# A change to a kernel

A Trainium2 kernel in Tile for eight cores. Each change is traced through the code before it is run; then its result is given, and at the end why.

## The inputs

From the reference program:

~~~python
kernel_name = 'mk_recurrent_d1_jaxref_r8_7eb575'
~~~

The reference program's inputs, by name, type and shape, before any split over the cores:

~~~text
L0_attn_x: bfloat16 [32, 256, 128]
L0_attn_W_q: bfloat16 [128, 128]
L0_attn_b_q: bfloat16 [128]
L0_attn_W_k: bfloat16 [128, 128]
L0_attn_b_k: bfloat16 [128]
L0_attn_W_v: bfloat16 [128, 128]
L0_attn_b_v: bfloat16 [128]
L0_attn_W_o: bfloat16 [128, 128]
L0_attn_b_o: bfloat16 [128]
L0_attn_rel_k_table: bfloat16 [5, 8]
L0_attn_rel_v_table: bfloat16 [5, 8]
L0_ffn_gate_w: bfloat16 [128, 8]
L0_ffn_gate_b: bfloat16 [8]
L0_ffn_w1: bfloat16 [8, 128, 512]
L0_ffn_b1: bfloat16 [8, 512]
L0_ffn_w2: bfloat16 [8, 512, 128]
L0_ffn_b2: bfloat16 [8, 128]
~~~

## The kernel

This version passes the check below.

~~~python
import math
import concourse.bass as bass
import concourse.tile as tile
from concourse import mybir
from concourse.libnrt import PhysicalAddress, get_dma_mask_from_physical, logical_to_physical_core_id
BF = mybir.dt.bfloat16
F32 = mybir.dt.float32
I32 = mybir.dt.int32
U32 = mybir.dt.uint32
ALU = mybir.AluOpType
ACT = mybir.ActivationFunctionType
AX = mybir.AxisListType
B, S, E, H, D = 4, 256, 128, 16, 8
NT = 8
FF, NE = 512, 8
NBLK = 23
NSLOT = NBLK * 128
ROW = 130
WROW = 1028
NEG = -30000.0
SC = 1.0 / math.sqrt(8.0)
def input_shard_spec():
    return {"L0_attn_x": (("core_a", "core_b", "hbm"), None, None)}
def kernel(tc, ins, outs):
    nc = tc.nc
    out = outs[0]
    x = ins["L0_attn_x"]
    V, A, G, T, SY = nc.vector, nc.scalar, nc.gpsimd, nc.tensor, nc.sync
    with (
        tc.sbuf_pool(name="const", bufs=1) as cp,
        tc.sbuf_pool(name="work", bufs=1) as wp,
        tc.sbuf_pool(name="rot", bufs=2) as rp,
        tc.sbuf_pool(name="hid", bufs=6) as hr,
        tc.psum_pool(name="psum", bufs=8) as pp,
        tc.tile_pool(name="dram", bufs=1, space=bass.MemoryType.DRAM) as dp,
    ):
        PS = lambda shape, dt=F32: pp.tile(shape, dt, name="ps")
        sp_order = tc.manual_schedule(engines={mybir.EngineType.SP})
        sp_order.__enter__()
        xt = wp.tile([128, NT, 128], BF, name="xt")
        xv = x[:, :, :].rearrange("b (n p) e -> p (b n) e", p=128)
        SY.dma_start(xt[:, 0:4, :], xv[:, 0:4, :])
        A.dma_start(xt[:, 4:8, :], xv[:, 4:8, :])
        wq = cp.tile([128, 128], BF, name="wq")
        wk = cp.tile([128, 128], BF, name="wk")
        wv = cp.tile([128, 128], BF, name="wv")
        wo = cp.tile([128, 128], BF, name="wo")
        gw = cp.tile([128, NE], BF, name="gw")
        rows = cp.tile([2, 128], BF, name="rows")
        relkT = cp.tile([8, 5], BF, name="relkT")
        relv = cp.tile([128, 5, 8], BF, name="relv")
        bvb = cp.tile([128, 128], BF, name="bvb")
        gbb = cp.tile([128, NE], BF, name="gbb")
        bob = cp.tile([128, 128], BF, name="bob")
        b2 = cp.tile([NE, 128], BF, name="b2")
        SY.dma_start(gw[:], ins["L0_ffn_gate_w"][:, :])
        A.dma_start(gbb[:], ins["L0_ffn_gate_b"][:].partition_broadcast(128))
        SY.dma_start(wq[:], ins["L0_attn_W_q"][:, :])
        A.dma_start(wk[:], ins["L0_attn_W_k"][:, :])
        SY.dma_start(rows[0:1, :], ins["L0_attn_b_q"][:].unsqueeze(0))
        SY.dma_start(rows[1:2, :], ins["L0_attn_b_k"][:].unsqueeze(0))
        SY.dma_start(relkT[:], ins["L0_attn_rel_k_table"][:, :].rearrange("r d -> d r"), allow_slow_non_contiguous=True)
        ident = cp.tile([128, 128], BF, name="ident")
        G.memset(ident[:], 1.0)
        G.affine_select(ident[:], ident[:], pattern=[[1, 128]], compare_op=ALU.is_equal, fill=0.0, base=0, channel_multiplier=-1)
        summ = cp.tile([128, 16], BF, name="summ")
        G.memset(summ[:], 1.0)
        G.affine_select(summ[:], summ[:], pattern=[[-8, 16]], compare_op=ALU.is_ge, fill=0.0, base=0, channel_multiplier=1)
        G.affine_select(summ[:], summ[:], pattern=[[8, 16]], compare_op=ALU.is_ge, fill=0.0, base=7, channel_multiplier=-1)
        seld = cp.tile([8, 16, 8], BF, name="seld")
        G.memset(seld[:], 1.0)
        G.affine_select(seld[:], seld[:], pattern=[[0, 16], [-1, 8]], compare_op=ALU.is_equal, fill=0.0, base=0, channel_multiplier=1)
        xg = dp.tile([NSLOT, ROW], BF, name="xg")
        yd = dp.tile([2048 + NSLOT, 128], BF, name="yd")
        gx = wp.tile([128, NBLK, ROW], BF, name="gx")
        wb = wp.tile([128, NBLK, WROW], BF, name="wb")
        wall = cp.tile([128, NE, WROW], BF, name="wall")
        fid = cp.tile([128, NBLK], I32, name="fid")
        G.iota(fid[:], pattern=[[1, NBLK]], base=2048, channel_multiplier=NBLK)
        G.memset(gx[:].bitcast(I32)[:, :, 0:64], 0)
        G.tensor_copy(gx[:].bitcast(I32)[:, :, 64], fid[:])
        ones = cp.tile([128, 128], BF, name="ones")
        V.memset(ones[:], 1.0)
        mean1 = cp.tile([128, 128], BF, name="mean1")
        V.memset(mean1[:], 1.0 / 128.0)
        CA = cp.tile([128, 1156], BF, name="CA")
        CB = cp.tile([128, 1156], BF, name="CB")
        cview = lambda a: (
            a[:, 0:512].rearrange("p (k c) -> p k c", c=128),
            a[:, 512:640],
            a[:, 640:772].rearrange("p (h c) -> p h c", c=33),
            a[:, 772:1156].rearrange("p (h c) -> p h c", c=96),
        )
        dview = lambda a: (
            a[:, 0:512].rearrange("p (j k) -> p j k", k=128),
            a[:, 512:1024].rearrange("p (j k) -> p j k", k=128),
            a[:, 1024:1156].rearrange("p (h c) -> p h c", c=33),
        )
        ek, bk, tm, bm = cview(CA[0:32, :])
        sd, sj, ts = dview(CB[0:32, :])
        V.memset(CA[0:32, 0:640], 1.0)
        V.memset(CA[0:32, 640:1156], 0.0)
        G.affine_select(ek, ek, pattern=[[-32, 4], [1, 128]], compare_op=ALU.is_equal, fill=0.0, base=0, channel_multiplier=-1)
        G.affine_select(tm, tm, pattern=[[0, 4], [-1, 33]], compare_op=ALU.is_ge, fill=NEG, base=-1, channel_multiplier=1)
        G.affine_select(bm, bm, pattern=[[0, 4], [-1, 96]], compare_op=ALU.is_ge, fill=NEG, base=-1, channel_multiplier=32)
        G.affine_select(bk, bk, pattern=[[1, 128]], compare_op=ALU.is_ge, fill=0.0, base=0, channel_multiplier=-32)
        G.affine_select(bk, bk, pattern=[[-1, 128]], compare_op=ALU.is_ge, fill=0.0, base=31, channel_multiplier=32)
        iota8i = cp.tile([128, 8], I32, name="iota8i")
        G.iota(iota8i[:], pattern=[[1, 8]], base=0, channel_multiplier=0)
        iota8 = cp.tile([128, 8], F32, name="iota8")
        G.tensor_copy(iota8[:], iota8i[:])
        thr = cp.tile([128, 8], F32, name="thr")
        G.tensor_scalar(thr[:], iota8[:], 128.0, None, ALU.mult)
        iotabi = cp.tile([1, NBLK], I32, name="iotabi")
        G.iota(iotabi[:], pattern=[[1, NBLK]], base=0, channel_multiplier=0)
        iotab = cp.tile([1, NBLK], F32, name="iotab")
        G.tensor_copy(iotab[:], iotabi[:])
        upper = cp.tile([128, 128], BF, name="upper")
        G.memset(upper[:], 1.0)
        G.affine_select(upper[:], upper[:], pattern=[[1, 128]], compare_op=ALU.is_gt, fill=0.0, base=0, channel_multiplier=-1)
        ltri = cp.tile([128, 8, 8], F32, name="ltri")
        G.memset(ltri[:], 1.0)
        G.affine_select(ltri[:], ltri[:], pattern=[[1, 8], [-1, 8]], compare_op=ALU.is_gt, fill=0.0, base=0, channel_multiplier=0)
        ids = cp.tile([128, NT, 2], I32, name="ids")
        G.iota(ids[:], pattern=[[128, NT], [1024, 2]], base=0, channel_multiplier=1)
        xr = wp.tile([128, NT, 2, ROW], BF, name="xr")
        G.tensor_copy(xr[:].bitcast(I32)[:, :, :, 64], ids[:])
        b1t = cp.tile([128, NE, 4], BF, name="b1t")
        SY.dma_start(xg[:, :].rearrange("(p j) w -> p j w", p=128), gx[:])
        SY.dma_start(wv[:], ins["L0_attn_W_v"][:, :])
        SY.dma_start(relv[:], ins["L0_attn_rel_v_table"][:, :].partition_broadcast(128))
        SY.dma_start(bvb[:], ins["L0_attn_b_v"][:].partition_broadcast(128))
        for r in range(1, 4):
            SY.dma_start(CA[32 * r : 32 * r + 32, :], CA[0:32, :])
        SY.dma_start(wall[:, :, 0:512], ins["L0_ffn_w1"][:, :, :].rearrange("e h f -> h e f"))
        SY.dma_start(b1t[:], ins["L0_ffn_b1"][:, :].rearrange("e (p c) -> p e c", c=4))
        SY.dma_start(wall[:, :, 512:1024], ins["L0_ffn_w2"][:, :, :].rearrange("e (p c) h -> p e (c h)", c=4))
        G.tensor_scalar(wall[:, :, 1024:1028], b1t[:], -1.0, None, ALU.mult)
        st = wp.tile([128, NT, 6], F32, name="st")
        mv = wp.tile([128, NT, 2], F32, name="mv")
        for n in range(NT):
            V.bn_stats(st[:, n, :], xt[:, n, :])
        for n in range(NT):
            V.bn_aggr(mv[:, n, :], st[:, n, :])
        rstd = wp.tile([128, NT], F32, name="rstd")
        nmr = wp.tile([128, NT], F32, name="nmr")
        ve = wp.tile([128, NT], F32, name="ve")
        half = cp.tile([128, NT], F32, name="half")
        V.memset(half[:], -0.5)
        V.tensor_scalar(ve[:], mv[:, :, 1], 1e-5, None, ALU.add)
        G.tensor_tensor(rstd[:], ve[:], half[:], ALU.pow)
        blk = cp.tile([32, 128], BF, name="blk")
        G.memset(blk[:], 1.0)
        G.affine_select(blk[:], blk[:], pattern=[[1, 128]], compare_op=ALU.is_ge, fill=0.0, base=96, channel_multiplier=-32)
        G.affine_select(blk[:], blk[:], pattern=[[-1, 128]], compare_op=ALU.is_ge, fill=0.0, base=-65, channel_multiplier=32)
        G.affine_select(blk[:], blk[:], pattern=[[1, 128]], compare_op=ALU.is_ge, fill=0.0, base=-32, channel_multiplier=0)
        G.memset(sj, 1.0)
        G.affine_select(sj, sj, pattern=[[-1, 4], [0, 128]], compare_op=ALU.is_equal, fill=0.0, base=0, channel_multiplier=1)
        G.memset(ts, 0.0)
        G.affine_select(ts, ts, pattern=[[0, 4], [1, 33]], compare_op=ALU.is_ge, fill=NEG, base=-2, channel_multiplier=-1)
        G.tensor_tensor(sd, sj, blk[:].unsqueeze(1).to_broadcast([32, 4, 128]), ALU.add)
        EK, BK, TM, BM = cview(CA[:])
        SD, SJ, TS = dview(CB[:])
        mng = wp.tile([128, NT, 4, 32], BF, name="mng")
        G.memset(mng[:], 0.0)
        G.affine_select(mng[:, :, :, 4:7], mng[:, :, :, 4:7], pattern=[[0, NT], [0, 4], [-32, 3]], compare_op=ALU.is_ge, fill=NEG, base=-32, channel_multiplier=1)
        for r in range(1, 4):
            SY.dma_start(CB[32 * r : 32 * r + 32, :], CB[0:32, :])
        SY.dma_start(wo[:], ins["L0_attn_W_o"][:, :])
        SY.dma_start(bob[:], ins["L0_attn_b_o"][:].partition_broadcast(128))
        SY.dma_start(b2[:], ins["L0_ffn_b2"][:, :])
        hm = cp.tile([128, 4], F32, name="hm")
        V.tensor_reduce(hm[:], summ[:].rearrange("p (r j) -> p j r", j=4), axis=AX.X, op=ALU.add)
        bps = PS([128, 2], BF)
        T.transpose(bps[:], rows[:], ident[0:2, 0:2])
        bT = cp.tile([128, 2], F32, name="bT")
        V.tensor_copy(bT[:], bps[:])
        bqs = cp.tile([128, 1], F32, name="bqs")
        V.tensor_scalar(bqs[:], bT[:, 0:1], SC, None, ALU.mult)
        rps = PS([128, 5])
        T.matmul(rps[:], seld[:].rearrange("a h d -> a (h d)"), relkT[:], start=True, stop=True)
        rk = cp.tile([128, 5], F32, name="rk")
        V.tensor_copy(rk[:], rps[:])
        rkd = cp.tile([128, 2], F32, name="rkd")
        V.tensor_scalar(rkd[:, 0:1], rk[:, 2:3], rk[:, 0:1], None, ALU.subtract)
        V.tensor_scalar(rkd[:, 1:2], rk[:, 1:2], rk[:, 0:1], None, ALU.subtract)
        xT = wp.tile([128, NT * 128], BF, name="xT")
        xnTp = wp.tile([128, 2 + NT * 128], BF, name="xnTp")
        V.memset(xnTp[:, 0:2], 0.0)
        xnT = xnTp[:, 2:]
        pst = PS([128, 1024], BF)
        for n in range(NT):
            T.transpose(pst[:, n * 128 : (n + 1) * 128], xt[:, n, :], ident[:])
        A.copy(xT[:], pst[:])
        xn = xr[:, :, 0, 0:128]
        V.scalar_tensor_tensor(nmr[:], mv[:, :, 0], -1.0, rstd[:], ALU.mult, ALU.mult)
        for n in range(NT):
            if n % 4 < 2:
                V.tensor_scalar(xn[:, n, :], xt[:, n, :], mv[:, n, 0:1], rstd[:, n : n + 1], ALU.subtract, ALU.mult)
            else:
                A.activation(xn[:, n, :], xt[:, n, :], ACT.Identity, bias=nmr[:, n : n + 1], scale=rstd[:, n : n + 1])
        for c in range(2):
            pst2 = PS([128, 512], BF)
            for n in range(4):
                T.transpose(pst2[:, n * 128 : (n + 1) * 128], xn[:, 4 * c + n, :], ident[:])
            V.tensor_copy(xnT[:, c * 512 : (c + 1) * 512], pst2[:])
        V.tensor_copy(xr[:, :, 1, 0:128], xn)
        gps = PS([128, 72])
        T.matmul(gps[:, 64:72], ones[:], gw[:], start=True, stop=True)
        for n in range(NT):
            T.matmul(gps[:, n * 8 : n * 8 + 8], xT[:, n * 128 : (n + 1) * 128], gw[:], start=True, stop=True)
        gsb = wp.tile([128, 72], F32, name="gsb")
        V.tensor_copy(gsb[:], gps[:])
        lg = wp.tile([128, NT, 8], F32, name="lg")
        mx8 = wp.tile([128, NT, 8], F32, name="mx8")
        gm = wp.tile([128, NT, 8], F32, name="gm")
        V.tensor_tensor(gm[:], gsb[:, 64:72].unsqueeze(1).to_broadcast([128, NT, 8]), mv[:, :, 0:1].to_broadcast([128, NT, 8]), ALU.mult)
        V.tensor_tensor(lg[:], gsb[:, 0:64].rearrange("p (n e) -> p n e", e=8), gm[:], ALU.subtract)
        V.tensor_tensor(lg[:], lg[:], rstd[:].unsqueeze(2).to_broadcast([128, NT, 8]), ALU.mult)
        V.tensor_tensor(lg[:], lg[:], gbb[:].unsqueeze(1).to_broadcast([128, NT, 8]), ALU.add)
        ix8 = wp.tile([128, NT, 8], U32, name="ix8")
        for n in range(NT):
            V.max(mx8[:, n, :], lg[:, n, :])
            V.max_index(ix8[:, n, :], mx8[:, n, :], lg[:, n, :])
        ixf = wp.tile([128, NT, 2], F32, name="ixf")
        V.tensor_copy(ixf[:], ix8[:, :, 0:2])
        oh = wp.tile([128, NT, 2, 8], F32, name="oh")
        V.tensor_tensor(oh[:], iota8[:].unsqueeze(1).unsqueeze(1).to_broadcast([128, NT, 2, 8]), ixf[:].unsqueeze(3).to_broadcast([128, NT, 2, 8]), ALU.is_equal)
        mskb = wp.tile([128, NT, 8], BF, name="mskb")
        V.tensor_tensor(mskb[:], oh[:, :, 0, :], oh[:, :, 1, :], ALU.add)
        rkp = PS([128, 9, 8])
        T.matmul(rkp[:, 0:8, :], upper[:], mskb[:], start=True, stop=False, skip_group_check=True)
        for n in range(NT):
            T.matmul(rkp[:, n + 1 : 9, :], ones[:], mskb[:, n : n + 1, :].to_broadcast([128, 8 - n, 8]), start=False, stop=True, skip_group_check=True)
        cmp = wp.tile([128, 8, 8], F32, name="cmp")
        nb = wp.tile([128, 8], F32, name="nb")
        V.tensor_tensor(cmp[:], rkp[:, 8, :].unsqueeze(2).to_broadcast([128, 8, 8]), thr[:].unsqueeze(1).to_broadcast([128, 8, 8]), ALU.is_gt)
        V.tensor_reduce(nb[:], cmp[:], axis=AX.X, op=ALU.add)
        cm2 = wp.tile([128, 8, 8], F32, name="cm2")
        bb = wp.tile([128, 8], F32, name="bb")
        V.tensor_tensor(cm2[:], nb[:].unsqueeze(1).to_broadcast([128, 8, 8]), ltri[:], ALU.mult)
        V.tensor_reduce(bb[:], cm2[:], axis=AX.X, op=ALU.add)
        pos = wp.tile([128, NT, 8], F32, name="pos")
        V.scalar_tensor_tensor(pos[:], bb[:].unsqueeze(1).to_broadcast([128, NT, 8]), 128.0, rkp[:, 0:8, :], ALU.mult, ALU.add)
        V.tensor_tensor(oh[:], oh[:], pos[:].unsqueeze(2).to_broadcast([128, NT, 2, 8]), ALU.mult)
        posk = wp.tile([128, NT, 2], F32, name="posk")
        V.tensor_reduce(posk[:], oh[:], axis=AX.X, op=ALU.add)
        slot = wp.tile([128, NT, 2], U32, name="slot")
        V.tensor_copy(slot[:], posk[:])
        bend = wp.tile([1, 8], F32, name="bend")
        V.tensor_tensor(bend[:], bb[0:1, :], nb[0:1, :], ALU.add)
        cm3 = wp.tile([1, NBLK, 8], F32, name="cm3")
        V.tensor_tensor(cm3[:], iotab[:].unsqueeze(2).to_broadcast([1, NBLK, 8]), bend[:].unsqueeze(1).to_broadcast([1, NBLK, 8]), ALU.is_ge)
        ebf = wp.tile([1, NBLK], F32, name="ebf")
        V.tensor_reduce(ebf[:], cm3[:], axis=AX.X, op=ALU.add)
        ebi = wp.tile([1, NBLK], I32, name="ebi")
        V.tensor_scalar(ebi[:], ebf[:], 7.0, None, ALU.min)
        for n in range(NT):
            for k in range(2):
                i_ = G.indirect_dma_start(out=xg[:, :], out_offset=bass.IndirectOffsetOnAxis(ap=slot[:, n, k : k + 1], axis=0), in_=xr[:, n, k, :], in_offset=None)
                tc.declare_no_dep(i_.ins, group="xg", reason="rows are distinct")
                tc.add_to_no_dep_group("xg", i_.ins)
        gxd = xg[:, :].rearrange("(j p) w -> p j w", p=128)
        GR = [(0, 4), (4, 8), (8, 16), (16, 23)]
        for j in range(NBLK):
            if j == 10:
                for a, b in GR:
                    SY.dma_start(gx[:, a:b, :], gxd[:, a:b, :])
            e = SY.value_load(ebi[0:1, j : j + 1], min_val=0, max_val=NE - 1)
            SY.dma_start(wb[:, j, :], wall[:, bass.ds(e, 1), :].rearrange("p a w -> p (a w)"))
        QT = wp.tile([128, 1024], BF, name="QT")
        KT = wp.tile([128, 1024], BF, name="KT")
        Qm = wp.tile([128, 4, 1024], BF, name="Qm")
        for c in range(2):
            sl = slice(c * 512, (c + 1) * 512)
            qp, kp = PS([128, 512]), PS([128, 512])
            T.matmul(qp[:], wq[:], xnT[:, sl], start=True, stop=True)
            T.matmul(kp[:], wk[:], xnT[:, sl], start=True, stop=True)
            A.activation(QT[:, sl], qp[:], ACT.Identity, bias=bqs[:], scale=SC)
            A.activation(KT[:, sl], kp[:], ACT.Identity, bias=bT[:, 1:2], scale=1.0)
            for j in range(4):
                V.tensor_scalar(Qm[:, j, sl], QT[:, sl], hm[:, j : j + 1], None, ALU.mult)
        prd = wp.tile([128, 2, 1024], BF, name="prd")
        bsc = wp.tile([128, NT, 2, 16], F32, name="bsc")
        bvr = cp.tile([128, 3, 128], BF, name="bvr")
        for i in range(3):
            G.tensor_tensor(
                bvr[:, i, :].rearrange("p (h d) -> p h d", d=8),
                bvb[:].rearrange("p (h d) -> p h d", d=8),
                relv[:, i, :].unsqueeze(1).to_broadcast([128, 16, 8]),
                ALU.add,
            )
        Vx = wp.tile([128, 3, NT, 16, 9], BF, name="Vx")
        V.memset(Vx[:, :, :, :, 8:9], 1.0)
        def values():
            for i in (2, 1, 0):
                for hf in range(2):
                    vp = PS([128, 4, 128])
                    T.matmul(vp[:], mean1[:], bvr[:, i : i + 1, :].to_broadcast([128, 4, 128]), start=True, stop=False, skip_group_check=True)
                    for n in range(4):
                        o = 2 + (4 * hf + n) * 128 - (1 if i == 1 else 0)
                        T.matmul(vp[:, n, :], xnTp[:, o : o + 128], wv[:], start=False, stop=True, skip_group_check=True)
                    A.copy(Vx[:, i, 4 * hf : 4 * hf + 4, :, 0:8], vp[:].rearrange("p n (h d) -> p n h d", d=8))
        def bands():
            V.memset(prd[:, 1, 0:1], 0.0)
            V.scalar_tensor_tensor(prd[:, 0, :], KT[:], rkd[:, 0:1], QT[:], ALU.add, ALU.mult)
            V.scalar_tensor_tensor(prd[:, 1, 1:1024], KT[:, 0:1023], rkd[:, 1:2], QT[:, 1:1024], ALU.add, ALU.mult)
            bnp = PS([128, NT, 2, 16])
            for n in range(NT):
                for i in range(2):
                    T.matmul(bnp[:, n, i, :], prd[:, i, n * 128 : (n + 1) * 128], summ[:], start=True, stop=True)
            V.tensor_copy(bsc[:], bnp[:])
            for n in range(0, NT, 2):
                V.memset(bsc[0:1, n, 1, :], NEG)
        mxr = wp.tile([128, NT, 16], F32, name="mxr")
        mT = wp.tile([128, 1024], BF, name="mT")
        bs2 = wp.tile([128, NT, 2, 16], F32, name="bs2")
        be = wp.tile([128, NT, 2, 16], BF, name="be")
        zz = wp.tile([128, 2, NT, 16, 9], BF, name="zz")
        RG = lambda r: slice(32 * r, 32 * r + 32)
        MORD = [(1, 0, 0), (1, 1, 0), (1, 2, 0), (1, 3, 0), (1, 0, 1), (1, 1, 1), (1, 2, 1), (1, 3, 1), (0, 0, 0), (0, 1, 0), (0, 2, 0), (0, 3, 0)]
        EORD = [(w, (r + 2) % 4, p) for w, r, p in MORD]
        def mtile(b, wide, r, jp):
            sp = PS([128, 512])
            rs, ops, c0 = RG(r), [], b * 256
            if wide:
                v, nh, j0, q0, w, d0 = sp[:].rearrange("p (j c) -> p j c", c=256), 2, 2 * jp, c0 + 128, 256, 128
            else:
                v, nh, j0, q0, w, d0 = sp[:].rearrange("p (j c) -> p j c", c=128), 4, 0, c0, 128, 0
            for jj in range(nh):
                ops.append((v[:, jj, :], Qm[rs, j0 + jj, q0 : q0 + 128], KT[rs, c0 : c0 + w]))
            ops.append((v[:, :, d0 + 32 : d0 + 128], BK[rs, :], BM[rs, 0:nh, :]))
            for kk in range(4):
                lo = 1 if (kk == 0 and not wide) else 0
                ops.append((v[:, :, d0 + 32 * kk - 1 + lo : d0 + 32 * kk + 32], EK[rs, kk, :], TM[rs, 0:nh, lo:33]))
            def fin():
                h0 = 4 * r + j0
                V.tensor_reduce(mxr[:, 2 * b + wide, h0 : h0 + nh], v, axis=AX.X, op=ALU.max)
            return ops, fin
        def etile(b, P0, P1, wide, r, jp):
            sp = PS([128, 512])
            rs, ops, c0 = RG(r), [], b * 256
            if wide:
                nh, j0 = 2, 2 * jp
                v = sp[:].rearrange("p (j c) -> p j c", c=256)
                for jj in range(2):
                    ops.append((v[:, jj, :], KT[rs, c0 : c0 + 128], Qm[rs, j0 + jj, c0 : c0 + 256]))
                for jj in range(2):
                    ops.append((v[:, jj, 0:128], SD[rs, j0 + jj, :], mT[rs, c0 : c0 + 128]))
                    ops.append((v[:, jj, 128:256], SJ[rs, j0 + jj, :], mT[rs, c0 + 128 : c0 + 256]))
            else:
                nh, j0 = 4, 0
                v = sp[:].rearrange("p (j c) -> p j c", c=128)
                for j in range(4):
                    ops.append((v[:, j, :], KT[rs, c0 + 128 : c0 + 256], Qm[rs, j, c0 + 128 : c0 + 256]))
                for j in range(4):
                    ops.append((v[:, j, :], SD[rs, j, :], mT[rs, c0 + 128 : c0 + 256]))
            for kk in range(4):
                w = 32 if (kk == 3 and not wide) else 33
                ops.append((v[:, :, 32 * kk : 32 * kk + w], EK[rs, kk, :], TS[rs, 0:nh, 0:w]))
            def fin():
                h0 = 4 * r + j0
                A.activation((P0 if wide else P1)[:, h0 : h0 + nh, :], v, ACT.Exp)
            return ops, fin
        def emit(tiles):
            lists = [t[0] for t in tiles]
            for i in range(max(len(l) for l in lists)):
                for l in lists:
                    if i < len(l):
                        o, lh, rh = l[i]
                        T.matmul(o, lh, rh, start=i == 0, stop=i == len(l) - 1, skip_group_check=True)
            for t in tiles:
                t[1]()
        def after_max(b):
            n0 = 2 * b
            for i in range(2):
                V.tensor_tensor(mxr[:, n0 : n0 + 2, :], mxr[:, n0 : n0 + 2, :], bsc[:, n0 : n0 + 2, i, :], ALU.max)
            v4 = lambda ap: ap.rearrange("p n (r j) -> p n r j", j=4)
            V.tensor_scalar(mng[:, n0 : n0 + 2, :, 0:4], v4(mxr[:, n0 : n0 + 2, :]), -1.0, None, ALU.mult)
            mps = PS([128, 256], BF)
            for k in range(2):
                T.transpose(mps[:, k * 128 : (k + 1) * 128], mng[:, n0 + k].rearrange("p r k -> p (r k)"), ident[:])
            A.copy(mT[:, b * 256 : (b + 1) * 256], mps[:])
            for i in range(2):
                V.tensor_tensor(v4(bs2[:, n0 : n0 + 2, i, :]), v4(bsc[:, n0 : n0 + 2, i, :]), mng[:, n0 : n0 + 2, :, 0:4], ALU.add)
            A.activation(be[:, n0 : n0 + 2], bs2[:, n0 : n0 + 2], ACT.Exp)
            for i, vi in ((0, 2), (1, 1)):
                for k in range(2):
                    (V if b == 0 else G).tensor_tensor(zz[:, i, n0 + k], Vx[:, vi, n0 + k], be[:, n0 + k, i, :].unsqueeze(2).to_broadcast([128, 16, 9]), ALU.mult)
        s = wp.tile([128, NT, 128], F32, name="s")
        rden = wp.tile([128, NT, 16], F32, name="rden")
        def pv(b, P0, P1):
            O = rp.tile([128, 2, 16, 8], BF, name="O")
            for qb in range(2):
                n = 2 * b + qb
                op = PS([128, 16, 9])
                for i in range(2):
                    T.matmul(op[:], ident[:], zz[:, i, n], start=i == 0, stop=False, skip_group_check=True)
                for h in range(H):
                    T.matmul(op[:, h, :], P0[:, h, qb * 128 : qb * 128 + 128], Vx[:, 0, 2 * b, h, :], start=False, stop=qb == 0, skip_group_check=True)
                    if qb:
                        T.matmul(op[:, h, :], P1[:, h, :], Vx[:, 0, 2 * b + 1, h, :], start=False, stop=True, skip_group_check=True)
                V.reciprocal(rden[:, n, :], op[:, :, 8])
                V.tensor_tensor(O[:, qb], op[:, :, 0:8], rden[:, n, :].unsqueeze(2).to_broadcast([128, 16, 8]), ALU.mult)
            otp = PS([128, 256], BF)
            for k in range(2):
                T.transpose(otp[:, k * 128 : (k + 1) * 128], O[:, k].rearrange("p h d -> p (h d)"), ident[:])
            OT = rp.tile([128, 256], BF, name="OT")
            A.copy(OT[:], otp[:])
            sp = PS([128, 2, 128])
            T.matmul(sp[:], mean1[:], bob[:].unsqueeze(1).to_broadcast([128, 2, 128]), start=True, stop=False, skip_group_check=True)
            for k in range(2):
                T.matmul(sp[:, k, :], OT[:, k * 128 : (k + 1) * 128], wo[:], start=False, stop=True, skip_group_check=True)
            A.activation(s[:, 2 * b : 2 * b + 2, :], sp[:], ACT.Copy, scale=0.5)
        yg = wp.tile([128, NBLK, 128], BF, name="yg")
        xgT = wp.tile([128, NBLK, 128], BF, name="xgT")
        fC = wp.tile([128, NT, 128], F32, name="fC")
        def consts_of_experts():
            eye8 = cp.tile([128, 8, 8], BF, name="eye8")
            G.memset(eye8[:], 1.0)
            G.affine_select(eye8[:], eye8[:], pattern=[[1, 8], [-1, 8]], compare_op=ALU.is_equal, fill=0.0, base=0, channel_multiplier=0)
            b1z = wp.tile([128, NE, 4, 8], BF, name="b1z")
            G.tensor_tensor(b1z[:], b1t[:].unsqueeze(3).to_broadcast([128, NE, 4, 8]), eye8[:].unsqueeze(2).to_broadcast([128, NE, 4, 8]), ALU.mult)
            cps = PS([8, 128])
            for e in range(NE):
                for c in range(4):
                    T.matmul(cps[:], b1z[:, e, c, :], wall[:, e, 512 + 128 * c : 640 + 128 * c], start=e + c == 0, stop=e * c == 21)
            Cst = wp.tile([8, 128], BF, name="Cst")
            V.tensor_tensor(Cst[:], cps[:], b2[:], ALU.add)
            mkT = wp.tile([8, 1024], BF, name="mkT")
            mkp = PS([8, 1024], BF)
            for n in range(NT):
                T.transpose(mkp[:, n * 128 : (n + 1) * 128], mskb[:, n, :], ident[:])
            A.copy(mkT[:], mkp[:])
            for hf in range(2):
                ap_ = PS([128, 4, 128])
                for n in range(4):
                    T.matmul(ap_[:, n, :], mkT[:, (4 * hf + n) * 128 : (4 * hf + n + 1) * 128], Cst[:], start=n == 0, stop=True, skip_group_check=True)
                A.copy(fC[:, 4 * hf : 4 * hf + 4, :], ap_[:])
        def ffn():
            h1s = {}
            def mm2(j0, j1):
                yp = PS([128, 2, 128])
                for j in range(j0, j1):
                    h1 = h1s[j]
                    for c in range(4):
                        T.matmul(yp[:, j - j0, :], h1[:, c, :], wb[:, j, 512 + 128 * c : 640 + 128 * c], start=c == 0, stop=c == 3, skip_group_check=True)
                A.copy(yg[:, j0:j1, :], yp[:, 0 : j1 - j0, :])
                for j in range(j0, j1):
                    i_ = G.indirect_dma_start(out=yd[:, :], out_offset=bass.IndirectOffsetOnAxis(ap=gx[:, j, 128:130].bitcast(U32), axis=0), in_=yg[:, j, :], in_offset=None)
                    tc.declare_no_dep(i_.ins, group="yd", reason="rows are distinct")
                    tc.add_to_no_dep_group("yd", i_.ins)
            done = 0
            for a, b in GR:
                tp = PS([128, 8, 128], BF)
                for j in range(a, b):
                    T.transpose(tp[:, j - a, :], gx[:, j, 0:128], ident[:])
                A.copy(xgT[:, a:b, :], tp[:, 0 : b - a, :])
                for j in range(a, b):
                    hp = PS([128, 4, 128])
                    w = wb[:, j, 0:512].rearrange("p (f c) -> p c f", c=4)
                    for c in range(4):
                        T.matmul(hp[:, c, :], w[:, c, :], xgT[:, j, :], start=True, stop=True, skip_group_check=True)
                    h1 = hr.tile([128, 4, 128], BF, name="h1")
                    V.tensor_tensor(h1[:], hp[:], wb[:, j, 1024:1028].unsqueeze(2).to_broadcast([128, 4, 128]), ALU.max)
                    h1s[j] = h1
                    while done + 2 <= j:
                        mm2(done, done + 2)
                        done += 2
                    yield
            while done < NBLK:
                mm2(done, min(done + 2, NBLK))
                done += 2
        fg = ffn()
        LAG, FFN_AT = 16, 26
        PP = {}
        blocks = 0
        for t in range(0, 48 + LAG, 2):
            quad, pm, pe = [], None, None
            for m in (t, t + 1):
                if m < 48:
                    quad.append(mtile(m // 12, *MORD[m % 12]))
                    pm = m
            for e in (t - LAG, t - LAG + 1):
                if 0 <= e < 48:
                    b = e // 12
                    if e % 12 == 0:
                        P0 = rp.tile([128, 16, 256], BF, name="P0")
                        P1 = rp.tile([128, 16, 128], BF, name="P1")
                        PP[b] = (P0, P1)
                    quad.append(etile(b, *PP[b], *EORD[e % 12]))
                    pe = e
            emit(quad)
            if t == 2:
                bands()
            if t == 6:
                values()
            if t == 14:
                consts_of_experts()
            if pm is not None and pm % 12 == 11:
                after_max(pm // 12)
            if pe is not None and pe % 12 == 11:
                pv(pe // 12, *PP[pe // 12])
            if t >= FFN_AT:
                want = -(-NBLK * (t - FFN_AT + 2) // (48 + LAG - 4 - FFN_AT))
                while blocks < min(want, NBLK):
                    next(fg, None)
                    blocks += 1
        for _ in fg:
            pass
        sp_order.__exit__(None, None, None)
        th = wp.tile([128, NT, 128], F32, name="th")
        f = fC
        yy = wp.tile([128, 2, NT, 128], BF, name="yy")
        for k in range(2):
            (SY, A)[k].dma_start(yy[:, k], yd[k * 1024 : (k + 1) * 1024, :].rearrange("(n p) e -> p n e", p=128))
        res = wp.tile([128, NT, 128], BF, name="res")
        ov = out[:, :, :].rearrange("b (n p) e -> p (b n) e", p=128)
        rcv = [wp.tile([128, 7, 2, 128], BF, name=f"rcv{b}") for b in range(B)]
        cc_ = tc.collective(replica_groups=[list(range(8))], shared_outs=[r[:] for r in rcv], sems=B)
        cc = cc_.__enter__()
        for b in range(B):
            ns = slice(2 * b, 2 * b + 2)
            V.tensor_tensor(th[:, ns], yy[:, 0, ns], yy[:, 1, ns], ALU.add)
            V.tensor_tensor(f[:, ns], th[:, ns], fC[:, ns], ALU.add)
            A.activation(th[:, ns], f[:, ns], ACT.Tanh, scale=0.5)
            G.tensor_tensor(f[:, ns], s[:, ns], f[:, ns], ALU.mult)
            V.scalar_tensor_tensor(f[:, ns], th[:, ns], 1.0, f[:, ns], ALU.add, ALU.mult)
            V.tensor_tensor(res[:, ns], f[:, ns], xt[:, ns], ALU.add)
            SY.dma_start(ov[:, ns, :], res[:, ns, :])
            for arm in tc.SwitchCoreId([mybir.EngineType.Pool, mybir.EngineType.SP]):
                me = arm.logical % 8
                base = arm.logical - me
                if me:
                    dst = logical_to_physical_core_id(base, arm.node_id_4, trn_type="TRN2")
                    pa = PhysicalAddress.from_phys(dst, node_id=arm.node_id_4)
                    full = get_dma_mask_from_physical(arm.pa.phys, dst)
                    eng = [k for k in range(16) if full >> k & 1][:8]
                    cc.remote_dma(rcv[b][:, me - 1], res[:, ns], remote_sem=cc.sems[b], pid=pa.pnc, routing_id=pa.rid, dma_engine_mask=sum(1 << k for k in eng))
                else:
                    if b == 0:
                        cc.wait_entry_barrier(synchronizes=[r[:] for r in rcv])
                    cc.wait_inc(cc.sems[b], 56, acquire=[rcv[b][:]])
                    for k in range(2):
                        SY.dma_start(ov[:, 8:64, :].rearrange("p (r n) e -> p r n e", n=8)[:, :, 2 * b + k, :], rcv[b][:, :, k, :])
        cc_.__exit__(None, None, None)
~~~

## The check

Each version is built for the chip and then run in the instruction-level simulator with its race detector on. The run must end, and the outputs must be finite and agree with the reference within bounds. A version can fail by a data race, a semaphore race, a deadlock, NaN or inf, wrong values, a read of memory that it has not written, or a refusal by the build. The simulator fills memory that was never written with NaN and refuses most reads of bytes that still belong to an earlier tile. Tile gives a tile its slot at its first write; tiles of one tag take their slots in the order in which the code first writes them, while other ready work may be reordered; a deadlock over slots is found when the kernel is built.

## Change 1, to the kernel above

~~~diff
--- before.py
+++ after.py
@@ -31,10 +31,13 @@
         tc.sbuf_pool(name="work", bufs=1) as wp,
         tc.sbuf_pool(name="rot", bufs=2) as rp,
         tc.sbuf_pool(name="hid", bufs=6) as hr,
-        tc.psum_pool(name="psum", bufs=8) as pp,
+        tc.psum_pool(name="psm", bufs=2) as pm_,
+        tc.psum_pool(name="pse", bufs=2) as pe_,
+        tc.psum_pool(name="psh", bufs=2) as ph_,
+        tc.psum_pool(name="psx", bufs=2) as px_,
         tc.tile_pool(name="dram", bufs=1, space=bass.MemoryType.DRAM) as dp,
     ):
-        PS = lambda shape, dt=F32: pp.tile(shape, dt, name="ps")
+        PS = lambda shape, dt=F32, pool=px_: pool.tile(shape, dt, name="ps")
         sp_order = tc.manual_schedule(engines={mybir.EngineType.SP})
         sp_order.__enter__()
         xt = wp.tile([128, NT, 128], BF, name="xt")
@@ -188,7 +191,7 @@
         xnTp = wp.tile([128, 2 + NT * 128], BF, name="xnTp")
         V.memset(xnTp[:, 0:2], 0.0)
         xnT = xnTp[:, 2:]
-        pst = PS([128, 1024], BF)
+        pst = PS([128, 1024], BF, pool=pm_)
         for n in range(NT):
             T.transpose(pst[:, n * 128 : (n + 1) * 128], xt[:, n, :], ident[:])
         A.copy(xT[:], pst[:])
@@ -200,12 +203,12 @@
             else:
                 A.activation(xn[:, n, :], xt[:, n, :], ACT.Identity, bias=nmr[:, n : n + 1], scale=rstd[:, n : n + 1])
         for c in range(2):
-            pst2 = PS([128, 512], BF)
+            pst2 = PS([128, 512], BF, pool=ph_)
             for n in range(4):
                 T.transpose(pst2[:, n * 128 : (n + 1) * 128], xn[:, 4 * c + n, :], ident[:])
             V.tensor_copy(xnT[:, c * 512 : (c + 1) * 512], pst2[:])
         V.tensor_copy(xr[:, :, 1, 0:128], xn)
-        gps = PS([128, 72])
+        gps = PS([128, 72], pool=pe_)
         T.matmul(gps[:, 64:72], ones[:], gw[:], start=True, stop=True)
         for n in range(NT):
             T.matmul(gps[:, n * 8 : n * 8 + 8], xT[:, n * 128 : (n + 1) * 128], gw[:], start=True, stop=True)
@@ -228,7 +231,7 @@
         V.tensor_tensor(oh[:], iota8[:].unsqueeze(1).unsqueeze(1).to_broadcast([128, NT, 2, 8]), ixf[:].unsqueeze(3).to_broadcast([128, NT, 2, 8]), ALU.is_equal)
         mskb = wp.tile([128, NT, 8], BF, name="mskb")
         V.tensor_tensor(mskb[:], oh[:, :, 0, :], oh[:, :, 1, :], ALU.add)
-        rkp = PS([128, 9, 8])
+        rkp = PS([128, 9, 8], pool=ph_)
         T.matmul(rkp[:, 0:8, :], upper[:], mskb[:], start=True, stop=False, skip_group_check=True)
         for n in range(NT):
             T.matmul(rkp[:, n + 1 : 9, :], ones[:], mskb[:, n : n + 1, :].to_broadcast([128, 8 - n, 8]), start=False, stop=True, skip_group_check=True)
@@ -273,7 +276,7 @@
         Qm = wp.tile([128, 4, 1024], BF, name="Qm")
         for c in range(2):
             sl = slice(c * 512, (c + 1) * 512)
-            qp, kp = PS([128, 512]), PS([128, 512])
+            qp, kp = PS([128, 512], pool=pm_), PS([128, 512], pool=pe_)
             T.matmul(qp[:], wq[:], xnT[:, sl], start=True, stop=True)
             T.matmul(kp[:], wk[:], xnT[:, sl], start=True, stop=True)
             A.activation(QT[:, sl], qp[:], ACT.Identity, bias=bqs[:], scale=SC)
@@ -295,7 +298,7 @@
         def values():
             for i in (2, 1, 0):
                 for hf in range(2):
-                    vp = PS([128, 4, 128])
+                    vp = PS([128, 4, 128], pool=ph_)
                     T.matmul(vp[:], mean1[:], bvr[:, i : i + 1, :].to_broadcast([128, 4, 128]), start=True, stop=False, skip_group_check=True)
                     for n in range(4):
                         o = 2 + (4 * hf + n) * 128 - (1 if i == 1 else 0)
@@ -320,8 +323,8 @@
         RG = lambda r: slice(32 * r, 32 * r + 32)
         MORD = [(1, 0, 0), (1, 1, 0), (1, 2, 0), (1, 3, 0), (1, 0, 1), (1, 1, 1), (1, 2, 1), (1, 3, 1), (0, 0, 0), (0, 1, 0), (0, 2, 0), (0, 3, 0)]
         EORD = [(w, (r + 2) % 4, p) for w, r, p in MORD]
-        def mtile(b, wide, r, jp):
-            sp = PS([128, 512])
+        def mtile(b, wide, r, jp, pool):
+            sp = PS([128, 512], pool=pool)
             rs, ops, c0 = RG(r), [], b * 256
             if wide:
                 v, nh, j0, q0, w, d0 = sp[:].rearrange("p (j c) -> p j c", c=256), 2, 2 * jp, c0 + 128, 256, 128
@@ -337,8 +340,8 @@
                 h0 = 4 * r + j0
                 V.tensor_reduce(mxr[:, 2 * b + wide, h0 : h0 + nh], v, axis=AX.X, op=ALU.max)
             return ops, fin
-        def etile(b, P0, P1, wide, r, jp):
-            sp = PS([128, 512])
+        def etile(b, P0, P1, wide, r, jp, pool):
+            sp = PS([128, 512], pool=pool)
             rs, ops, c0 = RG(r), [], b * 256
             if wide:
                 nh, j0 = 2, 2 * jp
@@ -384,6 +387,8 @@
             for i in range(2):
                 V.tensor_tensor(v4(bs2[:, n0 : n0 + 2, i, :]), v4(bsc[:, n0 : n0 + 2, i, :]), mng[:, n0 : n0 + 2, :, 0:4], ALU.add)
             A.activation(be[:, n0 : n0 + 2], bs2[:, n0 : n0 + 2], ACT.Exp)
+        def band_values(b):
+            n0 = 2 * b
             for i, vi in ((0, 2), (1, 1)):
                 for k in range(2):
                     (V if b == 0 else G).tensor_tensor(zz[:, i, n0 + k], Vx[:, vi, n0 + k], be[:, n0 + k, i, :].unsqueeze(2).to_broadcast([128, 16, 9]), ALU.mult)
@@ -416,17 +421,16 @@
         xgT = wp.tile([128, NBLK, 128], BF, name="xgT")
         fC = wp.tile([128, NT, 128], F32, name="fC")
         def consts_of_experts():
-            eye8 = cp.tile([128, 8, 8], BF, name="eye8")
-            G.memset(eye8[:], 1.0)
-            G.affine_select(eye8[:], eye8[:], pattern=[[1, 8], [-1, 8]], compare_op=ALU.is_equal, fill=0.0, base=0, channel_multiplier=0)
-            b1z = wp.tile([128, NE, 4, 8], BF, name="b1z")
-            G.tensor_tensor(b1z[:], b1t[:].unsqueeze(3).to_broadcast([128, NE, 4, 8]), eye8[:].unsqueeze(2).to_broadcast([128, NE, 4, 8]), ALU.mult)
-            cps = PS([8, 128])
+            cps = PS([128, 8])
             for e in range(NE):
                 for c in range(4):
-                    T.matmul(cps[:], b1z[:, e, c, :], wall[:, e, 512 + 128 * c : 640 + 128 * c], start=e + c == 0, stop=e * c == 21)
+                    T.matmul(cps[:, e : e + 1], wall[:, e, 512 + 128 * c : 640 + 128 * c], b1t[:, e, c : c + 1], start=e + c == 0, stop=c == 3, skip_group_check=True)
+            CT_ = wp.tile([128, 8], BF, name="CT_")
+            V.tensor_copy(CT_[:], cps[:])
+            ctp = PS([8, 128], BF)
+            T.transpose(ctp[:], CT_[:], ident[:])
             Cst = wp.tile([8, 128], BF, name="Cst")
-            V.tensor_tensor(Cst[:], cps[:], b2[:], ALU.add)
+            V.tensor_tensor(Cst[:], ctp[:], b2[:], ALU.add)
             mkT = wp.tile([8, 1024], BF, name="mkT")
             mkp = PS([8, 1024], BF)
             for n in range(NT):
@@ -457,7 +461,7 @@
                     T.transpose(tp[:, j - a, :], gx[:, j, 0:128], ident[:])
                 A.copy(xgT[:, a:b, :], tp[:, 0 : b - a, :])
                 for j in range(a, b):
-                    hp = PS([128, 4, 128])
+                    hp = PS([128, 4, 128], pool=ph_)
                     w = wb[:, j, 0:512].rearrange("p (f c) -> p c f", c=4)
                     for c in range(4):
                         T.matmul(hp[:, c, :], w[:, c, :], xgT[:, j, :], start=True, stop=True, skip_group_check=True)
@@ -472,40 +476,51 @@
                 mm2(done, min(done + 2, NBLK))
                 done += 2
         fg = ffn()
-        LAG, FFN_AT = 16, 26
+        LAG, FFN_AT = 16, 24
         PP = {}
-        blocks = 0
-        for t in range(0, 48 + LAG, 2):
-            quad, pm, pe = [], None, None
-            for m in (t, t + 1):
-                if m < 48:
-                    quad.append(mtile(m // 12, *MORD[m % 12]))
-                    pm = m
-            for e in (t - LAG, t - LAG + 1):
-                if 0 <= e < 48:
+        blocks, m, e = 0, 0, 0
+        for step in range(100):
+            if m >= 48 and e >= 48:
+                break
+            em = m - LAG > e or m >= 48
+            if em and m < 48:
+                kinds = [("m", pm_), ("m", pm_), ("e", pe_), ("e", pe_)]
+            elif m < 48:
+                kinds = [("m", pm_), ("m", pm_), ("m", pe_), ("m", pe_)]
+            else:
+                kinds = [("e", pm_), ("e", pm_), ("e", pe_), ("e", pe_)]
+            quad, ends = [], []
+            for kind, pool in kinds:
+                if kind == "m":
+                    quad.append(mtile(m // 12, *MORD[m % 12], pool))
+                    if m % 12 == 11:
+                        ends.append((after_max, (m // 12,)))
+                    m += 1
+                else:
                     b = e // 12
                     if e % 12 == 0:
                         P0 = rp.tile([128, 16, 256], BF, name="P0")
                         P1 = rp.tile([128, 16, 128], BF, name="P1")
                         PP[b] = (P0, P1)
-                    quad.append(etile(b, *PP[b], *EORD[e % 12]))
-                    pe = e
+                        band_values(b)
+                    rot = 0 if len(set(k for k, _ in kinds)) == 1 else 2
+                    w_, r_, p_ = MORD[e % 12]
+                    quad.append(etile(b, *PP[b], w_, (r_ + rot) % 4, p_, pool))
+                    if e % 12 == 11:
+                        ends.append((pv, (b, *PP[b])))
+                    e += 1
             emit(quad)
-            if t == 2:
+            if step == 0:
                 bands()
-            if t == 6:
+            for fn, a in ends:
+                fn(*a)
+            if step == 3:
                 values()
-            if t == 14:
+            if step == 4:
                 consts_of_experts()
-            if pm is not None and pm % 12 == 11:
-                after_max(pm // 12)
-            if pe is not None and pe % 12 == 11:
-                pv(pe // 12, *PP[pe // 12])
-            if t >= FFN_AT:
-                want = -(-NBLK * (t - FFN_AT + 2) // (48 + LAG - 4 - FFN_AT))
-                while blocks < min(want, NBLK):
+            if m > FFN_AT:
+                for _ in range(2):
                     next(fg, None)
-                    blocks += 1
         for _ in fg:
             pass
         sp_order.__exit__(None, None, None)
~~~

### Trace

1. The hunks, in order.
 - Pools: one 8-slot PSUM pool becomes `psm`, `pse`, `psh` and `psx`, 2 slots each. `PS` takes a `pool`, default `px_`.
 - `pst` and `qp` go to `pm_`, `gps` and `kp` to `pe_`, `pst2`, `rkp`, `vp` and `hp` to `ph_`. `mtile` and `etile` take a pool argument.
 - `after_max` loses its `zz` products, which become `band_values(b)`.
 - `consts_of_experts` drops `eye8` and `b1z`. `cps` becomes `[128, 8]`, with new tiles `CT_` and `ctp`.
 - The main loop is replaced: quads of four tiles, counters `m` and `e`, a conditional rotation `rot`, an `ends` list, step-numbered helper calls, and two FFN blocks per step.

2. PSUM space. The Trainium skill's PSUM page gives 8 banks of 2 KiB per partition. Four pools of 2 make 8. The largest tiles are `pst`, `tp` and `mkp`, 1024 bf16 = 2048 bytes, and `[128, 512]` and `[128, 4, 128]` fp32 = 2048 bytes. Each fits one bank.

3. Loop counters by hand. Steps 0 to 3 take `m` 0→16 with `e` = 0. At step 4, `m - LAG > e` is 0 > 0, false, so `m` goes to 20. At step 5 it is 4 > 0, mixed: `m` = 22, `e` = 2. The gap `m - e` then stays 20, so the test stays true. After 14 mixed steps (5 to 18) `m` = 48 and `e` = 28. Steps 19 to 23 take `e` 28→48 by fours, and step 24 breaks. No index passes 47.

4. Does the changing `rot` leave some score tile unwritten? Mixed steps use `rot` = 2, pure `e` steps use 0. A switch inside a group of four would repeat two row groups and skip two, leaving part of `P0` unwritten. The switch is at `e` = 28, which is 4 modulo 12, the start of a group. Before it, `e` = 24..27 covers `r` = 2,3,0,1. After it, 28..31 covers 0,1,2,3 at `p` = 1, and 32..35 covers the narrow tiles. All 12 tiles of block 2 are written exactly once; block 3 is wholly unrotated, blocks 0 and 1 wholly rotated.

5. Producers before readers.
 - `bands()` runs at step 0; `after_max(0)` runs at step 2 (`m` = 11), after `bsc` is written.
 - `values()` runs at step 3. `after_max` no longer reads `Vx`; `band_values(0)` does so at step 5.
 - `be` and `mT`: `after_max(1)` is at step 6 (`m` = 22, 23), and `e` = 12 starts at step 11. `after_max(2)` is at step 12 and `e` = 24 starts at step 17. `after_max(3)` is at step 18 and `e` = 36 starts at step 21.
 - `zz` for block b is written at `e % 12 == 0`, and `pv(b)` reads it at `e % 12 == 11`. Blocks take distinct `n` slices.

6. `rot` pool slots. `P0` has 2 slots; block 2's first write (step 17) needs block 0's reader, `pv(0)`, traced at step 10 (`e` = 10, 11). Block 3 at step 21 needs `pv(1)`, at step 16 (`e` = 22, 23). Each release lies earlier in the code.

7. Can two slots per PSUM tag deadlock? A quad holds two tiles of `pm_` and two of `pe_`, and `emit` writes them in list order, then runs each `fin`, which frees them. For its `pm_` and `pe_` slots the next quad waits only for those `fin` reads. In `ph_`, `rkp` lives until `pos`, which needs no later `ph_` tile; `vp` and `hp` each end in one read.
 In `px_` the order is `bps`, `rps`, `bnp`, `mps`, `cps`, `ctp`, `mkp`, two `ap_`, `mps`, `tp`, then `yp`, `op`, `otp`, `sp` and more. `cps` is released by `V.tensor_copy(CT_[:], cps[:])` before `ctp` is needed. `op` ends at its division and needs `ident`, `zz`, `P0`, `P1`, `Vx`. `tp` waits on the gather DMAs, which depend on routing and not on attention. No tile waits for a later one of its own tag, so the slot order has no cycle.

8. Bank sharing between row tiles. The skill warns that TensorE writes from different row tiles into one bank collide. Every `ops` entry of a tile uses the same `rs`, and every tile has its own bank. A bank handed to another row group is first written after the old tile's `fin` read, which itself follows that tile's matmuls. The interleaving in `emit` therefore never mixes row tiles in a bank.

9. The new `cps`. Output `cps[:, e : e + 1]` is `[128, 1]`, stationary `wall[:, e, 512 + 128c : 640 + 128c]` is `[128, 128]`, moving `b1t[:, e, c : c + 1]` is `[128, 1]`, all bf16 inputs over 128 partitions. `lhsT.T @ rhs` gives, for each h, the sum over p of w2·b1; four c complete 512 terms. That is the old sum, transposed.

10. Do the accumulate flags survive? `start=e + c == 0` is set once. By the skill, that clears the bank's bits over all four quadrants, as M = 128. Column 0 is then set and `c` = 1..3 add. At `e` = 1, `c` = 0, column 1's bit is clear, so it overwrites; `c` = 1 adds. At `e` = 7, `c` = 3 the last column completes. Only one group's clear occurs, so no partial sum is lost.

11. `CT_` is written whole, `[128, 8]` bf16, before the transpose. `T.transpose(ctp[:], CT_[:], ident[:])` turns `[128, 8]` into `[8, 128]`, bf16 in and out, 128 contiguous elements, so pairs are aligned. `V.tensor_tensor(Cst[:], ctp[:], b2[:], ALU.add)` has one PSUM input, and a bf16 PSUM read is allowed. The extra cost is one bf16 rounding of a bias term, with `Cst` already bf16. The `b1t` load is traced long before step 4, and `wall` columns 512:1024 likewise.

12. FFN pacing. After step 6, `m` = 24, so `m > 24` is first true at step 7. Seventeen steps of two calls make 34, against 23 yields plus the final call. `next(fg, None)` on a finished generator is harmless. `h1` has at most three live (`done + 2 <= j`) against `bufs=6`.

13. Names. `e` is rebound to 0 after the `value_load` loop; `consts_of_experts` has its own local `e`, and `ffn` its own `a`, `b`. `for fn, a in ends` touches neither. `emit(quad)` precedes the `ends` calls, so the maxima are traced before `after_max`.

14. Weighing. No unwritten read, slot cycle, illegal operand or lost partial sum appears. The riskiest new access is `pv(2)` reading `P0` across the rotation change; it is closed by the switch landing on `e` = 28, a multiple of four. The two-slot `px_` chain comes second, closed by each tile being read out before its successors need it. The forecast is that the version passes.

Verdict before the run: it passes the check (chance of passing: 87 in 100).

### Result

The version passed the check.

## Why change 1 passed

A near version read memory that it had not written, or went out of bounds:

~~~text
concourse.bass_interp.WorkerFailure: Worker process crashed during simulation: 1 (exit code 1), 2 (exit code 1), 3 (exit code 1), 4 (exit code 1), 5 (exit code 1), 6 (exit code 1), 7 (exit code 1), 8 (exit code 1)
Worker 1 raised RuntimeError: Attempt to read data for sbuf tensor Vx_696 (id: 80) accessed memory that's partially uninitialized
(The other workers' errors are in this exception's `raised`, and on stderr.)
~~~

From that version to this one:

~~~diff
--- before.py
+++ after.py
@@ -388,4 +388,6 @@
                 V.tensor_tensor(v4(bs2[:, n0 : n0 + 2, i, :]), v4(bsc[:, n0 : n0 + 2, i, :]), mng[:, n0 : n0 + 2, :, 0:4], ALU.add)
             A.activation(be[:, n0 : n0 + 2], bs2[:, n0 : n0 + 2], ACT.Exp)
+        def band_values(b):
+            n0 = 2 * b
             for i, vi in ((0, 2), (1, 1)):
                 for k in range(2):
@@ -501,4 +503,5 @@
                         P1 = rp.tile([128, 16, 128], BF, name="P1")
                         PP[b] = (P0, P1)
+                        band_values(b)
                     rot = 0 if len(set(k for k, _ in kinds)) == 1 else 2
                     w_, r_, p_ = MORD[e % 12]
~~~

The place most likely to break was the order of the writers of `Vx` and its first reader. Early steps now take four `mtile`s each, so the tile with `m` = 11 falls in step 2, and `after_max(0)` runs there. `values()`, the only writer of `Vx[:, i, 4 * hf : 4 * hf + 4, :, 0:8]`, is called at `step == 3`. Before that, only column 8 has data, from `V.memset(Vx[:, :, :, :, 8:9], 1.0)`.

In the near version the `zz` products still stood in `after_max`, so step 2 read all nine columns of `Vx[:, vi, n0 + k]`. Its message names `Vx_696` as "partially uninitialized", which fits one column written out of nine. The differing lines put those products into `band_values` and call it at `e % 12 == 0`. The first such call is in step 5, after `values()`; blocks 1 to 3 follow in steps 11, 17 and 21. Each call also comes after the `after_max` that writes its `be`: steps 2, 6, 12 and 18.

In the kernel before the change, `values()` ran at `t == 6` and `after_max(0)` at `t` = 10. The deciding rule is the check's: memory must be written before a read, in the order the code traces them.

On a chip. No chip run of this version is shown, and a pass in the simulator leaves that open.

The trace in hindsight. The forecast was right. Step 5 decided it: "`after_max` no longer reads `Vx`; `band_values(0)` does so at step 5", two steps after `values()`. The recount of `m` and `e`, slots, groups and FFN calls agrees. Step 14 ranked the rotation switch as riskiest, while the near version's run shows that the `Vx` order was the one that failed. The pass settles, for the simulator, the rotation change at `e` = 28, the two-slot `px_` chain and the transposed `cps` sum.

To carry over. When a loop is repacked so that early steps consume more tiles, recompute the step of each end-of-block helper and compare it with the step of every one-off producer that it reads; a ones column set by a memset does not make the rest of the tile written.
